# A change to a kernel

A Trainium2 kernel in Tile for eight cores. Each change is traced through the code before it is run; then its result is given, and at the end why.

## The inputs

From the reference program:

~~~python
kernel_name = 'mk_seq_preln_d1_jaxref_r8_d16aee'
_drawn_inputs = setup_float32
def setup_float32(seed: int=0):
    np.random.seed(seed)
    _w = jnp.asarray
    def _L0_attn_setup():
        import jax, jax.numpy as jnp
        import numpy as np
        LN_EPS = 1e-05
        def _phi(x):
            return jax.nn.elu(x) + 1.0
        key = jax.random.key(0)
        ks = jax.random.split(key, 5)
        B, N, D = (4, 1024, 128)
        s = 1.0 / np.sqrt(D)
        return {'H': jax.random.normal(ks[0], (B, N, D), dtype=jnp.float32), 'W_qkv': jax.random.normal(ks[1], (3 * D, D), dtype=jnp.float32) * s, 'b_qkv': jax.random.normal(ks[2], (3 * D,), dtype=jnp.float32) * 0.01, 'W_proj': jax.random.normal(ks[3], (D, D), dtype=jnp.float32) * s, 'b_proj': jax.random.normal(ks[4], (D,), dtype=jnp.float32) * 0.01, 'gamma': jnp.ones((D,), dtype=jnp.float32), 'beta': jnp.zeros((D,), dtype=jnp.float32)}
    _L0_attn_in = _L0_attn_setup()
    def _L0_ffn_setup():
        import jax, jax.numpy as jnp
        import numpy as np
        D_MODEL = 128
        HIDDEN = 512
        N_EXPERTS = 8
        TOP_K = 2
        key = jax.random.key(0)
        k_x, k_r, k_w1, k_w2 = jax.random.split(key, 4)
        x = jax.random.normal(k_x, (2, 128, D_MODEL), dtype=jnp.float32)
        Wr = jax.random.normal(k_r, (D_MODEL, N_EXPERTS), dtype=jnp.float32) * 0.02
        W1 = jax.random.normal(k_w1, (N_EXPERTS, D_MODEL, HIDDEN), dtype=jnp.float32) * 0.02
        W2 = jax.random.normal(k_w2, (N_EXPERTS, HIDDEN, D_MODEL), dtype=jnp.float32) * 0.02
        return {'x': x, 'Wr': Wr, 'W1': W1, 'W2': W2}
    _L0_ffn_in = _L0_ffn_setup()
    _d = {'L0_attn_H': _L0_attn_in['H'], 'L0_attn_W_qkv': _L0_attn_in['W_qkv'], 'L0_attn_b_qkv': _L0_attn_in['b_qkv'], 'L0_attn_W_proj': _L0_attn_in['W_proj'], 'L0_attn_b_proj': _L0_attn_in['b_proj'], 'L0_attn_gamma': _L0_attn_in['gamma'], 'L0_attn_beta': _L0_attn_in['beta'], 'L0_ffn_Wr': _L0_ffn_in['Wr'], 'L0_ffn_W1': _L0_ffn_in['W1'], 'L0_ffn_W2': _L0_ffn_in['W2']}
    _x0 = _d['L0_attn_H']
    _d['L0_attn_H'] = jax.random.normal(jax.random.fold_in(jax.random.key(0), 1), (16, 256, 128), dtype=_x0.dtype)
    del _x0
    return _d
def setup_float32(seed=0):
    import zlib
    import numpy as np
    out = dict(_drawn_inputs(seed))
    spreads = {'L0_attn_gamma': (1.0, 0.2), 'L0_attn_beta': (0.0, 0.1)}
    factors = {'L0_ffn_Wr': 4.756, 'L0_ffn_W1': 4.547, 'L0_ffn_W2': 4.492}
    for name, (base, spread) in spreads.items():
        noise = np.random.default_rng([zlib.crc32(name.encode()), seed]).standard_normal(out[name].shape)
        drawn = base * np.exp(spread * noise) if base else spread * noise
        out[name] = jnp.asarray(drawn.astype(out[name].dtype))
    for name, factor in factors.items():
        out[name] = (out[name] * factor).astype(out[name].dtype)
    return out
def setup_inputs():
    return {k: jnp.asarray(v).astype(jnp.bfloat16) for k, v in setup_float32(0).items()}
~~~

## The kernel

This version passes the check below.

~~~python
import numpy as np
import ml_dtypes
import concourse.tile as tile
import concourse.bass as bass
from concourse import mybir
from concourse.libnrt import PhysicalAddress, get_dma_mask_from_physical, logical_to_physical_core_id
BF = mybir.dt.bfloat16
F32 = mybir.dt.float32
F16 = mybir.dt.float16
I32 = mybir.dt.int32
ALU = mybir.AluOpType
ACT = mybir.ActivationFunctionType
AX = mybir.AxisListType
ET = mybir.EngineType
GROUP = [list(range(8))]
NS = 960
BIG = 12582912.0
def input_shard_spec():
    return {"L0_attn_H": (("core_a", "core_b", "hbm"), None, None)}
def _consts():
    p = np.arange(128)
    ident = np.eye(128)
    cen = ident - 1.0 / 128
    ltri = p[:, None] < p[None, :]
    h_row = p // 8
    h_col = (p // 8 % 4) * 4 + p // 32
    m = h_row[:, None] == h_col[None]
    e = np.arange(8)
    ehx = np.tile(np.concatenate([np.tile(e / 2.0, 4), -0.25 * np.ones(8)])[None], (128, 1))
    cb = np.concatenate([ident, cen, m, ltri, ehx], 1).astype(ml_dtypes.bfloat16)
    sel = np.zeros((128, 128))
    sel[p, p // 64 * 64 + p % 2 * 32 + p % 64 // 2] = 1
    sel = sel.astype(ml_dtypes.bfloat16)
    mha = (p // 8 % 4)[:, None] == np.arange(4)[None]
    slot = p[:, None] + 128 * np.arange(8)[None]
    k = np.arange(7)
    row = np.concatenate([
        64 + 64 * e,
        [0], np.full(8, -BIG - 1),
        (k[:, None] + 6 - e[None]).ravel(),
    ])
    cf = np.concatenate([mha, slot, np.tile(row[None], (128, 1))], 1).astype(np.float32)
    return cb, sel, cf
def kernel(tc, ins, outs):
    nc = tc.nc
    H, Wqkv, bqkv = ins["L0_attn_H"], ins["L0_attn_W_qkv"], ins["L0_attn_b_qkv"]
    Wp, bp = ins["L0_attn_W_proj"], ins["L0_attn_b_proj"]
    gamma, beta = ins["L0_attn_gamma"], ins["L0_attn_beta"]
    Wr, W1, W2 = ins["L0_ffn_Wr"], ins["L0_ffn_W1"], ins["L0_ffn_W2"]
    out = outs[0]
    V, S, G, PE = nc.vector, nc.scalar, nc.gpsimd, nc.tensor
    cb_np, sel_np, cf_np = _consts()
    cbd = nc.inline_tensor(cb_np, name="cbd")
    seld = nc.inline_tensor(sel_np, name="seld")
    cfd = nc.inline_tensor(cf_np, name="cfd")
    with (
        tc.sbuf_pool(name="sb", bufs=1) as sb,
        tc.manual_schedule(engines={ET.PE, ET.SP, ET.Activation, ET.DVE, ET.Pool}),
    ):
        def T(shape, dt, name):
            return sb.tile(shape, dt, name=name)
        S.preload_act_table_set("natural_log_exp_and_others")
        h_sb = T([128, 4, 128], BF, "h_sb")
        for b in range(2):
            nc.sync.dma_start(out=h_sb[b * 64:(b + 1) * 64], in_=H[b].rearrange("(t r) d -> r t d", t=4))
        cb = T([128, 552], BF, "cb")
        nc.sync.dma_start(out=cb[:], in_=cbd[:, :])
        wq_sb = T([128, 3, 128], BF, "wq_sb")
        nc.sync.dma_start(out=wq_sb[:], in_=Wqkv[:, :].rearrange("(s p) c -> p s c", p=128))
        wp_sb = T([128, 128], BF, "wp_sb")
        nc.sync.dma_start(out=wp_sb[:], in_=Wp[:, :])
        wr_sb = T([128, 8], BF, "wr_sb")
        nc.sync.dma_start(out=wr_sb[:], in_=Wr[:, :])
        ga_c = T([128, 1], BF, "ga_c")
        nc.sync.dma_start(out=ga_c[:], in_=gamma[:, None])
        cf = T([128, 85], F32, "cf")
        nc.sync.dma_start(out=cf[:], in_=cfd[:, :])
        be_b = T([128, 128], BF, "be_b")
        nc.sync.dma_start(out=be_b[:], in_=beta[None, :].to_broadcast([128, 128]))
        bp_c = T([128, 1], BF, "bp_c")
        nc.sync.dma_start(out=bp_c[:], in_=bp[:, None])
        be_c = T([128, 1], BF, "be_c")
        nc.sync.dma_start(out=be_c[:], in_=beta[:, None])
        ga_b = T([128, 128], BF, "ga_b")
        nc.sync.dma_start(out=ga_b[:], in_=gamma[None, :].to_broadcast([128, 128]))
        wall = T([128, 2, 8, 512], BF, "wall")
        wo = T([128, 7, 2, 512], BF, "wo")
        sel = T([128, 2, 2, 32], BF, "sel")
        for e, f in ((0, 4), (4, 8)):
            nc.sync.dma_start(out=wall[:, 0, e:f], in_=W1[e:f].rearrange("e p c -> p e c"))
        nc.sync.dma_start(out=sel[:], in_=seld[:, :].rearrange("p (a b c) -> p a b c", a=2, b=2))
        for e, f in ((0, 4), (4, 8)):
            nc.sync.dma_start(out=wall[:, 1, e:f].rearrange("p e (c d) -> p (e c) d", c=4), in_=W2[e:f].rearrange("e (c p) d -> p (e c) d", p=128))
        bqz = T([128, 384], BF, "bqz")
        V.memset(bqz[:], 0.0)
        zw = T([128, 512], BF, "zw")
        V.memset(zw[:], 0.0)
        V.memset(bqz[0:2, 0:256], 1.0)
        onesq = T([128, 128], BF, "onesq")
        V.memset(onesq[:], 1.0)
        ones16 = T([128, 128], F16, "ones16")
        V.memset(ones16[:], 1.0)
        vx = T([128, 4, 132], BF, "vx")
        V.memset(vx[:, :, 128:132], 1.0)
        lg = T([128, 4, 9], F32, "lg")
        V.memset(lg[:], -3e38)
        rst = T([128, 4, 9], F32, "rst")
        V.memset(rst[:], 0.0)
        V.memset(rst[:, :, 0:1], -3e38)
        eps = T([128, 1], F32, "eps")
        V.memset(eps[:], 1e-5)
        mone = T([128, 1], F32, "mone")
        V.memset(mone[:], -1.0)
        mo = T([128, 9], F32, "mo")
        V.memset(mo[:], 7.0)
        xg = T([128, 1024], BF, "xg")
        ysl = T([128, 8, 128], BF, "ysl")
        V.memset(ysl[64:128, 7], 0.0)
        every = [T([128, 8, 256], BF, f"every{a}") for a in range(2)]
        G.dma_start(out=bqz[0:1, 256:384].rearrange("o (hb ha v) -> o hb ha v", hb=4, ha=4),
                    in_=bqkv[256:384].rearrange("(ha hb v) -> hb ha v", hb=4, ha=4)[None])
        G.dma_start(out=bqz[0:1, 0:256], in_=bqkv[None, 0:256])
        ioi = T([128, NS], I32, "ioi")
        G.iota(ioi[:], pattern=[[1, NS]], base=0, channel_multiplier=0)
        iof = T([128, NS], F16, "iof")
        G.tensor_copy(iof[:], ioi[:])
        ident, cen, mask, ltri, ehx = cb[:, 0:128], cb[:, 128:256], cb[:, 256:384], cb[:, 384:512], cb[:, 512:552]
        mha, slot = cf[:, 0:4], cf[:, 4:12]
        thr8, soff, k56 = cf[:, 12:20], cf[:, 20:29], cf[:, 29:85].rearrange("p (k e) -> p k e", k=7)
        pid = nc.partition_id(engines=[ET.SP, ET.Activation, ET.Pool])
        with tc.psum_pool(name="ps", bufs=1) as ps:
            def warm(n, tag, cols=256):
                wm = ps.tile([128, 512], F32, name=f"wm{nc.next_id()}", tag=tag)
                for _ in range(n):
                    PE.matmul(wm[:, 0:cols], lhsT=zw[:, 0:128], rhs=zw[:, 0:cols], start=True, stop=True)
            warm(13, "b1")
            HT_ps = ps.tile([128, 512], BF, name="HT_ps", tag="b2")
            for t in range(4):
                PE.transpose(HT_ps[:, t * 128:(t + 1) * 128], h_sb[:, t], ident)
            k_ps = [ps.tile([128, 2, 128], F32, name=f"k_ps{i}", tag=f"b{6 + i}") for i in range(2)]
            for i in range(2):
                PE.matmul(k_ps[i][:], lhsT=onesq[:], rhs=bqz[:, 128:256].unsqueeze(1).to_broadcast([128, 2, 128]), start=True, stop=False)
            wT_ps = ps.tile([128, 384], BF, name="wT_ps", tag="b1")
            for s in range(3):
                PE.transpose(wT_ps[:, s * 128:(s + 1) * 128], wq_sb[:, s], ident)
            wpz = T([128, 4, 128], BF, "wpz")
            wpv = wp_sb[:].rearrange("e (it ig i2 v) -> e it i2 ig v", it=2, ig=4, i2=2)
            def expand(eng, k):
                o, i = wpz[:, k].rearrange("p (a b c) -> p a b c", a=4, b=4), wpv[:, k // 2, k % 2].unsqueeze(2).to_broadcast([128, 4, 4, 8])
                eng.tensor_copy(o, i)
            st1 = T([128, 4, 6], F32, "st1")
            mv1 = T([128, 4, 2], F32, "mv1")
            r1 = T([128, 4], F32, "r1")
            xn = T([128, 4, 128], BF, "xn")
            for i in range(2):
                sl = slice(2 * i, 2 * i + 2)
                for t in (2 * i, 2 * i + 1):
                    V.bn_stats(st1[:, t], h_sb[:, t])
                for t in (2 * i, 2 * i + 1):
                    V.bn_aggr(mv1[:, t], st1[:, t])
                S.activation(r1[:, sl], mv1[:, sl, 1], ACT.Ln, bias=1e-5)
                S.activation(r1[:, sl], r1[:, sl], ACT.Exp, scale=-0.5)
            for k in range(4):
                expand(G, k)
            HT = T([128, 512], BF, "HT")
            for t in range(4):
                V.tensor_scalar(xn[:, t], h_sb[:, t], mv1[:, t, 0:1], r1[:, t:t + 1], op0=ALU.subtract, op1=ALU.mult)
            wT = T([128, 384], BF, "wT")
            S.copy(wT[:, 0:256], wT_ps[:, 0:256])
            S.copy(
                wT[:, 256:384].rearrange("p (hb ha v) -> p ha hb v", hb=4, ha=4),
                wT_ps[:, 256:384].rearrange("p (ha hb v) -> p ha hb v", hb=4, ha=4),
            )
            wc_ps = ps.tile([128, 8], F32, name="wc_ps", tag="b4")
            PE.matmul(wc_ps[:], lhsT=cen, rhs=wr_sb[:], start=True, stop=True)
            wrc = T([128, 8], F32, "wrc")
            S.copy(wrc[:], wc_ps[:])
            wz1_ps = ps.tile([128, 4, 128], F32, name="wz1_ps", tag="b0")
            wzb = T([128, 4, 128], BF, "wzb")
            gaf = T([128, 1], F32, "gaf")
            G.tensor_copy(gaf[:], ga_c[:])
            gm9 = T([128, 9], F32, "gm9")
            G.tensor_scalar(gm9[:, 8:9], gaf[:], 1.0 / 128, None, op0=ALU.mult)
            G.tensor_scalar(gm9[:, 0:8], wrc[:], gaf[:], None, op0=ALU.mult)
            gmb = T([128, 9], BF, "gmb")
            G.tensor_copy(gmb[:], gm9[:])
            gml = T([128, 9], BF, "gml")
            G.tensor_tensor(gml[:], gm9[:], gmb[:], op=ALU.subtract)
            wrh = T([128, 8], BF, "wrh")
            G.tensor_copy(wrh[:], wrc[:])
            wrl = T([128, 8], BF, "wrl")
            G.tensor_tensor(wrl[:], wrc[:], wrh[:], op=ALU.subtract)
            q1 = T([128, 4], F32, "q1")
            G.tensor_scalar(q1[:], r1[:], 1.0, None, op0=ALU.add)
            xT_ps = [ps.tile([128, 256], BF, name=f"xT_ps{i}", tag=f"b{5 - i}") for i in range(2)]
            xT = T([128, 512], BF, "xT")
            for t in range(2):
                PE.transpose(xT_ps[0][:, t * 128:(t + 1) * 128], xn[:, t], ident)
            for k in range(4):
                PE.matmul(wz1_ps[:, k], lhsT=wpz[:, k], rhs=cen, start=True, stop=True)
            for t in range(2):
                PE.transpose(xT_ps[1][:, t * 128:(t + 1) * 128], xn[:, 2 + t], ident)
            S.copy(xT[:, 0:256], xT_ps[0][:])
            V.tensor_copy(xT[:, 256:512], xT_ps[1][:])
            S.copy(wzb[:], wz1_ps[:])
            ek = T([128, 4, 128], BF, "ek")
            kk = T([128, 4, 128], BF, "kk")
            for t in range(4):
                PE.matmul(k_ps[t // 2][:, t % 2], lhsT=xT[:, t * 128:(t + 1) * 128], rhs=wT[:, 128:256], start=False, stop=t % 2 == 1)
            xv = xT[:].rearrange("p (t b r i) -> p b i t r", t=4, b=2, r=4)
            q_ps = [ps.tile([128, 256], F32, name=f"q_ps{b}", tag=f"b{1 - b}") for b in range(2)]
            for b in range(2):
                PE.matmul(q_ps[b][:], lhsT=bqz[:, 0:128], rhs=onesq[:].unsqueeze(1).to_broadcast([128, 2, 128]), start=True, stop=False)
                PE.matmul(q_ps[b][:], lhsT=wT[:, 0:128], rhs=xv[:, b], start=False, stop=True)
            R_ps = ps.tile([128, 9], F32, name="R_ps", tag="b4")
            PE.matmul(R_ps[:], lhsT=cen, rhs=gmb[:], start=True, stop=False)
            PE.matmul(R_ps[:], lhsT=cen, rhs=gml[:], start=False, stop=True)
            Rf = T([128, 9], F32, "Rf")
            Rb = T([128, 9], BF, "Rb")
            Rl = T([128, 9], BF, "Rl")
            v_ps = ps.tile([128, 4, 128], F32, name="v_ps", tag="b3")
            PE.matmul(v_ps[:], lhsT=onesq[:], rhs=bqz[:, 256:384].unsqueeze(1).to_broadcast([128, 4, 128]), start=True, stop=False)
            for t in range(4):
                PE.matmul(v_ps[:, t], lhsT=xT[:, t * 128:(t + 1) * 128], rhs=wT[:, 256:384], start=False, stop=t == 3)
            bsum = T([128, 1], F32, "bsum")
            V.tensor_reduce(bsum[:], be_b[:], axis=AX.X, op=ALU.add)
            wz1 = T([128, 4, 4, 128], BF, "wz1")
            wz3 = T([128, 4, 2, 4, 9], BF, "wz3")
            def masked(dst, src, ha):
                V.tensor_scalar(dst[:, ha], src, mha[:, ha:ha + 1], None, op0=ALU.mult)
            masked(wz1, wzb[:], 2)
            eqq = T([128, 512], BF, "eqq")
            qT = T([128, 512], BF, "qT")
            for i in range(2):
                sl = slice(2 * i, 2 * i + 2)
                S.activation(ek[:, sl], k_ps[i][:], ACT.Exp, bias=-1.0)
                V.scalar_tensor_tensor(kk[:, sl], k_ps[i][:], 1.0, ek[:, sl], op0=ALU.max, op1=ALU.min)
            for b in range(2):
                sl = slice(b * 256, b * 256 + 256)
                S.activation(eqq[:, sl], q_ps[b][:], ACT.Exp, bias=-1.0)
            S.copy(vx[:, :, 0:128], v_ps[:])
            S.copy(Rf[:], R_ps[:])
            S.copy(Rb[:], R_ps[:])
            g_ps = [ps.tile([128, 132], F32, name=f"g_ps{b}", tag=f"b{5 - b}") for b in range(2)]
            k1_ps = [ps.tile([128, 1], F32, name=f"k1_ps{b}", tag=f"b{6 + b}") for b in range(2)]
            for t in range(4):
                for b in range(2):
                    PE.matmul(k1_ps[b][:], lhsT=kk[b * 64:(b + 1) * 64, t], rhs=vx[b * 64:(b + 1) * 64, t, 128:129], start=t == 0, stop=t == 3)
            mhab = T([128, 4], BF, "mhab")
            G.tensor_copy(mhab[:], mha)
            G.tensor_tensor(wz1[:, 0], wzb[:], mhab[:, 0:1].unsqueeze(2).to_broadcast([128, 4, 128]), op=ALU.mult)
            kden = T([128, 2, 128], BF, "kden")
            kvbd = T([128, 2, 128], BF, "kvbd")
            for b in range(2):
                sl = slice(b * 256, b * 256 + 256)
                V.scalar_tensor_tensor(qT[:, sl], q_ps[b][:], 1.0, eqq[:, sl], op0=ALU.max, op1=ALU.min)
                V.tensor_scalar(kden[:, b], mask, k1_ps[b][:], None, op0=ALU.mult)
            D_ps = [ps.tile([128, 4, 4, 16], F32, name=f"D_ps{b}", tag=("b6", "b1")[b]) for b in range(2)]
            U_ps = [ps.tile([128, 4, 4, 16], F32, name=f"U_ps{b}", tag=("b7", "b3")[b]) for b in range(2)]
            rinv = T([128, 2, 2, 128], F32, "rinv")
            oT = T([128, 4, 2, 64], BF, "oT")
            qv = qT[:].rearrange("p (b it ig i2 j) -> p b ig it i2 j", b=2, it=2, ig=4, i2=2)
            def heads(dst, w_, b):
                for hb in range(4):
                    for ig in range(4):
                        PE.matmul(dst[b][ig * 32:ig * 32 + 32, :, hb, :].rearrange("p (a c) j -> p a c j", a=2), lhsT=w_[:, b, hb * 32:hb * 32 + 32],
                                  rhs=qv[:, b, ig], start=True, stop=True)
            def flat(x, its):
                return x[:, its.start * 2:its.stop * 2].rearrange("p k hb j -> p k (hb j)")
            both = slice(0, 2)
            heads(D_ps, kden, 0)
            for t in range(4):
                for b in range(2):
                    PE.matmul(g_ps[b][:, 0:128], lhsT=kk[b * 64:(b + 1) * 64, t], rhs=vx[b * 64:(b + 1) * 64, t, 0:128], start=t == 0, stop=t == 3)
            heads(D_ps, kden, 1)
            G.tensor_tensor(Rl[:], Rf[:], Rb[:], op=ALU.subtract)
            def rv(b, its):
                return rinv[:, b, its].rearrange("p i (k c) -> p (i k) c", k=2)
            S.activation(rv(0, both), flat(D_ps[0], both), ACT.Ln)
            S.activation(rv(0, both), rv(0, both), ACT.Exp, scale=-1.0)
            S.activation(rv(1, both), flat(D_ps[1], both), ACT.Ln)
            for it in range(2):
                S.activation(rv(1, slice(it, it + 1)), rv(1, slice(it, it + 1)), ACT.Exp, scale=-1.0)
            for b in range(2):
                V.tensor_tensor(kvbd[:, b], g_ps[b][:, 0:128], mask, op=ALU.mult)
            wz3_ps = ps.tile([128, 4, 9], F32, name="wz3_ps", tag="b6")
            for k in range(4):
                PE.matmul(wz3_ps[:, k], lhsT=wpz[:, k], rhs=Rb[:], start=True, stop=False)
                PE.matmul(wz3_ps[:, k], lhsT=wpz[:, k], rhs=Rl[:], start=False, stop=True)
            heads(U_ps, kvbd, 0)
            P1 = [(ps.tile([128, len(ts), 128], F32, name=f"P1{ts[0]}", tag=tag), ts) for tag, ts in (("b0", [0]), ("b5", [1]), ("b4", [2, 3]))]
            P3 = ps.tile([128, 4, 9], F32, name="P3", tag="b1")
            bpl = bp_c[:].to_broadcast([128, 128])
            d, ts = P1[0]
            PE.matmul(d[:], lhsT=bpl, rhs=cen.unsqueeze(1).to_broadcast([128, len(ts), 128]), start=True, stop=False)
            heads(U_ps, kvbd, 1)
            for d, ts in P1[1:]:
                PE.matmul(d[:], lhsT=bpl, rhs=cen.unsqueeze(1).to_broadcast([128, len(ts), 128]), start=True, stop=False)
            for n, r in enumerate((Rb[:], Rl[:])):
                PE.matmul(P3[:], lhsT=bpl, rhs=r.unsqueeze(1).to_broadcast([128, 4, 9]), start=n == 0, stop=False)
            lgb = T([128, 4, 8], F32, "lgb")
            wz3b = T([128, 2, 36], BF, "wz3b")
            V.tensor_copy(wz3b[:, 0], wz3_ps[:].rearrange("p k c -> p (k c)"))
            masked(wz1, wzb[:], 3)
            V.tensor_tensor(wz3b[:, 1], wz3_ps[:].rearrange("p k c -> p (k c)"), wz3b[:, 0], op=ALU.subtract)
            for b, its in ((0, both), (1, slice(0, 1)), (1, slice(1, 2))):
                V.scalar_tensor_tensor(oT[:, its.start * 2:its.stop * 2, b], rv(b, its), 1e6, flat(U_ps[b], its), op0=ALU.min, op1=ALU.mult)
            masked(wz1, wzb[:], 1)
            for a in range(4):
                S.activation(wz3[:, a].rearrange("p l k c -> p (l k c)"), wz3b[:].rearrange("p l c -> p (l c)"), ACT.Copy, scale=mha[:, a:a + 1])
            S.copy(HT[:], HT_ps[:])
            for i, ks in ((2, (0, 1)), (0, (0, 1)), (2, (2, 3)), (0, (2, 3)), (1, (0, 1, 2, 3))):
                d, ts = P1[i]
                for k in ks:
                    PE.matmul(d[:], lhsT=oT[:, k].rearrange("p b c -> p (b c)"), rhs=wz1[:, ts[0]:ts[-1] + 1, k], start=False, stop=k == 3)
            lb_ps = ps.tile([128, 5, 8], F32, name="lb_ps", tag="b2")
            for t in range(4):
                for n, r in enumerate((wrh, wrl)):
                    PE.matmul(lb_ps[:, t], lhsT=HT[:, t * 128:(t + 1) * 128], rhs=r[:], start=n == 0, stop=n == 1)
            for n, r in enumerate((wrh, wrl)):
                PE.matmul(lb_ps[:, 4], lhsT=be_c[:].to_broadcast([128, 128]), rhs=r[:], start=n == 0, stop=n == 1)
            base = T([128, 4, 128], F32, "base")
            G.tensor_tensor(base[:], h_sb[:], q1[:].unsqueeze(2).to_broadcast([128, 4, 128]), op=ALU.mult)
            mr = T([128, 4], F32, "mr")
            G.tensor_tensor(mr[:], mv1[:, :, 0], r1[:], op=ALU.mult)
            G.tensor_tensor(base[:], base[:], mr[:].unsqueeze(2).to_broadcast([128, 4, 128]), op=ALU.subtract)
            G.tensor_tensor(base[:], base[:], be_b[:].unsqueeze(1).to_broadcast([128, 4, 128]), op=ALU.add)
            bmean = T([128, 1], F32, "bmean")
            G.tensor_scalar(bmean[:], bsum[:], 1.0 / 128, None, op0=ALU.mult)
            mub = T([128, 4], F32, "mub")
            G.tensor_scalar(mub[:], mv1[:, :, 0], bmean[:], None, op0=ALU.add)
            st2 = T([128, 2, 6], F32, "st2")
            mv2 = T([128, 4, 2], F32, "mv2")
            junk = T([128, 4, 129], BF, "junk")
            r2 = T([128, 4], F32, "r2")
            g1 = T([128, 4, 128], F32, "g1")
            for t in range(2):
                V.bn_stats(st2[:, t], P1[2][0][:, t])
            for t in range(2):
                V.bn_aggr(mv2[:, 2 + t], st2[:, t])
            V.tensor_tensor(lgb[:], lb_ps[:, 0:4], q1[:].unsqueeze(2).to_broadcast([128, 4, 8]), op=ALU.mult)
            warm(2, "b6")
            for hl in range(2):
                for k in range(4):
                    PE.matmul(P3[:], lhsT=oT[:, k].rearrange("p b c -> p (b c)"), rhs=wz3[:, :, hl, k], start=False, stop=hl == 1 and k == 3)
            for t in range(2):
                S.activation(junk[:, t, 0:128], P1[t][0][:, 0], ACT.Square, scale=128 ** -0.5, accum_out=mv2[:, t, 1:2])
            S.activation(r2[:], mv2[:, :, 1], ACT.Ln, bias=1e-5)
            S.activation(r2[:], r2[:], ACT.Exp, scale=-0.5)
            def gammas(i):
                d, ts = P1[i]
                V.tensor_tensor(g1[:, ts[0]:ts[-1] + 1], d[:], ga_b[:].unsqueeze(1).to_broadcast([128, len(ts), 128]), op=ALU.mult)
            gammas(2)
            V.tensor_tensor(lgb[:], lgb[:], lb_ps[:, 4].unsqueeze(1).to_broadcast([128, 4, 8]), op=ALU.add)
            gammas(0)
            lgv = lg[:, :, 1:9]
            V.tensor_tensor(lgv, P3[:, :, 0:8], r2[:].unsqueeze(2).to_broadcast([128, 4, 8]), op=ALU.mult)
            mu = T([128, 4], F32, "mu")
            V.tensor_tensor(mu[:], P3[:, :, 8], r2[:], op=ALU.mult)
            V.tensor_tensor(lgv, lgv, lgb[:], op=ALU.add)
            gammas(1)
            seen = T([128, 4, 9], F32, "seen")
            V.tensor_tensor_scan(seen[:].rearrange("p a b -> p (a b)"), rst[:].rearrange("p a b -> p (a b)"), lg[:].rearrange("p a b -> p (a b)"), 0.0, op0=ALU.add, op1=ALU.max)
            xs = T([128, 4, 128], F32, "xs")
            V.scalar_tensor_tensor(xs[:, 3], g1[:, 3], r2[:, 3:4], base[:, 3], op0=ALU.mult, op1=ALU.add)
            m1 = seen[:, :, 8]
            eq = T([128, 4, 9], F32, "eq")
            V.tensor_tensor(eq[:], seen[:], m1.unsqueeze(2).to_broadcast([128, 4, 9]), op=ALU.is_equal)
            oh = T([128, 4, 8], BF, "oh")
            V.tensor_tensor(oh[:], eq[:, :, 1:9], eq[:, :, 0:8], op=ALU.subtract)
            t1 = T([128, 128], F32, "t1")
            xm = T([128, 4, 128], F32, "xm")
            xc = T([128, 4, 128], BF, "xc")
            ss3 = T([128, 4], F32, "ss3")
            r3 = T([128, 4], F32, "r3")
            me = T([128, 4], F32, "me")
            S.activation(t1[:], g1[:, 2], ACT.Copy, scale=r2[:, 2:3])
            G.tensor_tensor(xs[:, 2], t1[:], base[:, 2], op=ALU.add)
            for t in (0, 1):
                V.scalar_tensor_tensor(xs[:, t], g1[:, t], r2[:, t:t + 1], base[:, t], op0=ALU.mult, op1=ALU.add)
            G.tensor_tensor(mu[:], mu[:], mub[:], op=ALU.add)
            G.tensor_tensor(me[:], mu[:], mu[:], op=ALU.mult)
            X = T([128, 2, 2, 128], F32, "X")
            xd = tc.dram_tile([2, 4, 64, 128], F32, name="xd")
            for b in range(2):
                nc.sync.dma_start(out=xd[b].rearrange("t r d -> r t d"), in_=xs[b * 64:b * 64 + 64])
            G.tensor_tensor(xm[:, 2:4], xs[:, 2:4], mu[:, 2:4].unsqueeze(2).to_broadcast([128, 2, 128]), op=ALU.subtract)
            for t in (3, 2, 0, 1):
                S.activation(junk[:, t, 0:128], xs[:, t], ACT.Square, scale=128 ** -0.5, accum_out=ss3[:, t:t + 1])
            G.tensor_tensor(ss3[:], ss3[:], me[:], op=ALU.subtract)
            G.tensor_tensor(xm[:, 0:2], xs[:, 0:2], mu[:, 0:2].unsqueeze(2).to_broadcast([128, 2, 128]), op=ALU.subtract)
            S.activation(r3[:], ss3[:], ACT.Ln, bias=1e-5)
            S.activation(r3[:], r3[:], ACT.Exp, scale=-0.5)
            for t in (2, 3):
                S.activation(xc[:, t], xm[:, t], ACT.Copy, scale=r3[:, t:t + 1])
        with tc.psum_pool(name="fps", bufs=1, reuse_waits="tile") as fp:
            def warm(n, tag, cols=256):
                wm = fp.tile([128, 512], F32, name=f"wm{nc.next_id()}", tag=tag)
                for _ in range(n):
                    PE.matmul(wm[:, 0:cols], lhsT=zw[:, 0:128], rhs=zw[:, 0:cols], start=True, stop=True)
            warm(8, "rk")
            rk = fp.tile([128, 5, 8], F32, name="rk", tag="rk")
            PE.matmul(rk[:].rearrange("p a b -> p (a b)"), lhsT=onesq[:], rhs=ehx, start=True, stop=False)
            for u in range(4):
                PE.matmul(rk[:, u + 1:5], lhsT=onesq[:], rhs=oh[:, u].unsqueeze(1).to_broadcast([128, 4 - u, 8]), start=False, stop=False)
            PE.matmul(rk[:, 0:4], lhsT=ltri, rhs=oh[:], start=False, stop=True)
            warm(8, "pr")
            V.tensor_scalar(mo[:, 1:9], rk[:, 4], 0.9985 / 64, BIG, op0=ALU.mult, op1=ALU.add)
            ge = T([128, 4, 8], F32, "ge")
            V.tensor_tensor(ge[:], rk[:, 0:4], thr8.unsqueeze(1).to_broadcast([128, 4, 8]), op=ALU.is_ge)
            cum = T([128, 9], F32, "cum")
            V.tensor_tensor_scan(cum[:], soff, mo[:], 0.0, op0=ALU.add, op1=ALU.add)
            V.tensor_tensor(ge[:], ge[:], oh[:], op=ALU.mult)
            ro = T([128, 4, 16], F32, "ro")
            V.tensor_tensor(ro[:, :, 0:8], rk[:, 0:4], oh[:], op=ALU.mult)
            V.scalar_tensor_tensor(ro[:, :, 8:16], cum[:, 0:8].unsqueeze(1).to_broadcast([128, 4, 8]), 64.0, ge[:], op0=ALU.mult, op1=ALU.mult)
            le = T([128, 7, 8], F32, "le")
            V.tensor_tensor(le[:], cum[:, 1:9].unsqueeze(1).to_broadcast([128, 7, 8]), k56, op=ALU.is_le)
            pos = T([128, 4], F32, "pos")
            V.tensor_reduce(pos[:], ro[:], axis=AX.X, op=ALU.add)
            pos16 = T([128, 4], F16, "pos16")
            G.tensor_copy(pos16[:], pos[:])
            posd = tc.dram_tile([4, 128], F16, name="posd")
            nc.sync.dma_start(out=posd[:].rearrange("t p -> p t"), in_=pos16[:])
            G.tensor_tensor(xc[:, 0:2], xm[:, 0:2], r3[:, 0:2].unsqueeze(2).to_broadcast([128, 2, 128]), op=ALU.mult)
            S.preload_act_table_set("gelu_and_others")
            P_ = [T([128, NS], BF, f"P{t}") for t in range(4)]
            part = (slice(0, 256), slice(256, 512), slice(512, 768), slice(768, NS))
            xg_ps = [fp.tile([128, p_.stop - p_.start], F32, name=f"xg_ps{i}", tag=("x0", "x1", "y0", "pr")[i]) for i, p_ in enumerate(part)]
            def w(layer, tl, c):
                return wall[:, layer, tl, c * 128:c * 128 + 128] if tl < 8 else wo[:, tl - 8, layer, c * 128:c * 128 + 128]
            h_ps, hT = {}, {}
            def layer1(pr):
                n = 2 if pr < 7 else 1
                h_ps[pr] = fp.tile([128, 4, 128], F32, name=f"h_ps{pr}", tag={2: "sp", 5: "x0", 6: "rk", 7: "sp"}.get(pr, "h"), bufs=1 if pr in (2, 5, 6, 7) else 2)
                hT[pr] = T([128, 4, 128], BF, f"hT{pr}")
                for q in range(n):
                    for c in range(4):
                        PE.matmul(h_ps[pr][:, c, q * 64:q * 64 + 64], lhsT=w(0, 2 * pr + q, c), rhs=xg[:, pr * 128 + q * 64:pr * 128 + q * 64 + 64], start=True, stop=True)
                S.activation(hT[pr][:, :, 0:64 * n], h_ps[pr][:, :, 0:64 * n], ACT.Gelu)
            def layer2(pr0):
                ys = [fp.tile([128, 2 if pr0 < 6 else 1, 128], F32, name=f"y_ps{pr0}{i}", tag="h" if i else ("x1", "y0", "pr", "x1")[pr0 // 2], bufs=1 + i) for i in range(1 if pr0 < 6 else 2)]
                for i, pr in enumerate((pr0, pr0 + 1)):
                    n = 2 if pr < 7 else 1
                    y = ys[0][:, i] if pr0 < 6 else ys[i][:, 0]
                    for c in range(4):
                        for q in range(n):
                            PE.matmul(y[q * 64:q * 64 + 64], lhsT=hT[pr][:, c, q * 64:q * 64 + 64], rhs=w(1, 2 * pr + q, c), start=c == 0, stop=c == 3)
                if pr0 < 4:
                    V.tensor_copy(ysl[:, pr0:pr0 + 2], ys[0][:])
                elif pr0 < 6:
                    S.copy(ysl[:, pr0:pr0 + 2], ys[0][:])
                else:
                    S.copy(ysl[:, 6], ys[0][:, 0])
                    S.copy(ysl[0:64, 7], ys[1][0:64, 0])
            def scatter(i, ts=(2, 3, 0, 1)):
                sp = part[i] if i < 2 else slice(512, NS)
                for t in ts:
                    V.tensor_scalar(P_[t][:, sp], iof[:, sp], pos[:, t:t + 1], None, op0=ALU.is_equal)
            def gather(i, ts):
                for t in ts:
                    PE.matmul(xg_ps[i][:], lhsT=xc[:, t], rhs=P_[t][:, part[i]], start=t == 2, stop=t == 1)
            def slots(eng, i, lo, hi):
                (eng.copy if eng is S else eng.tensor_copy)(xg[:, lo:hi], xg_ps[i][:, lo - part[i].start:hi - part[i].start])
            PT = [T([128, 512], BF, f"PT{s}") for s in range(8)]
            def perm(eng, pr, bs=slice(0, 2)):
                eng.tensor_scalar(PT[pr][:].rearrange("q (b t r) -> q b t r", b=2, t=4)[:, bs], prow[:].rearrange("q (t b r) -> q b t r", t=4, b=2)[:, bs], slot[:, pr:pr + 1], None, op0=ALU.is_equal)
            def unsort(prs, a, ss=(0, 1)):
                for s in ss:
                    for pr in prs:
                        PE.matmul(out_ps[2 * a + s][:], lhsT=PT[pr][:, a * 256 + s:a * 256 + 256:2], rhs=ysl[:, pr], start=pr == 0, stop=pr == 7)
            scatter(0, (2, 3))
            eoff = T([128, 7], F32, "eoff")
            V.tensor_reduce(eoff[:], le[:], axis=AX.X, op=ALU.add)
            scatter(0, (0,))
            eoi = T([128, 7], I32, "eoi")
            V.tensor_scalar(eoi[:], eoff[:], 7.0, None, op0=ALU.min)
            scatter(0, (1,))
            prow = T([128, 512], F16, "prow")
            for k in (0, 2, 1, 3):
                if k == 2:
                    reg = nc.sync.value_load(eoi[0:1, k:k + 1], min_val=0, max_val=7)
                    nc.sync.dma_start(out=wo[:, k].unsqueeze(2), in_=wall[:, :, bass.ds(reg, 1)])
                    nc.sync.dma_start(out=prow[:], in_=posd[:].rearrange("t p -> (t p)")[None, :].to_broadcast([128, 512]))
                else:
                    reg = G.value_load(eoi[0:1, k:k + 1], min_val=0, max_val=7)
                    G.tensor_copy(wo[:, k].unsqueeze(2), wall[:, :, bass.ds(reg, 1)])
            nc.sync.dma_start(out=X[:].rearrange("p b s d -> p b (s d)"), in_=xd[:].rearrange("b t (x s) d -> (t x) b (s d)", s=2))
            scatter(1, (2, 3, 0))
            gather(0, (2, 3, 0, 1))
            slots(V, 0, 0, 128)
            slots(V, 0, 128, 256)
            scatter(1, (1,))
            gather(1, (2, 3, 0))
            layer1(0)
            gather(1, (1,))
            slots(S, 1, 256, 512)
            layer1(1)
            scatter(2)
            _, regs = nc.values_load_multi_w_load_instructions(eoi[0:1, 4:7], engines=[ET.DVE], min_val=0, max_val=7)
            def own(k):
                V.tensor_copy(wo[:, k].unsqueeze(2), wall[:, :, bass.ds(regs[k - 4], 1)])
            for t in (2, 3, 0):
                gather(2, (t,))
                gather(3, (t,))
            gather(2, (1,))
            layer1(2)
            slots(V, 2, 512, 640)
            slots(V, 2, 640, 768)
            gather(3, (1,))
            slots(S, 3, 768, 960)
            layer1(3)
            lg2 = T([128, 4, 8], F32, "lg2")
            m2 = T([128, 4], F32, "m2")
            z = T([128, 4], F32, "z")
            zb = T([128, 4], BF, "zb")
            zp = T([128, 4], F32, "zp")
            zs = T([128, 4, 4, 32], BF, "zs")
            own(4)
            own(5)
            layer1(4)
            layer1(5)
            own(6)
            layer1(6)
            layer1(7)
            V.scalar_tensor_tensor(lg2[:], oh[:], -1e30, lgv, op0=ALU.mult, op1=ALU.add)
            perm(V, 0)
            V.tensor_reduce(m2[:], lg2[:], axis=AX.X, op=ALU.max)
            perm(V, 1)
            V.tensor_tensor(z[:], m1, m2[:], op=ALU.subtract)
            perm(V, 2)
            V.tensor_tensor(z[:], z[:], r3[:], op=ALU.mult)
            S.activation(z[:], z[:], ACT.Tanh, scale=0.5)
            perm(G, 7)
            G.tensor_scalar(zb[:], z[:], 0.5, 0.5, op0=ALU.mult, op1=ALU.add)
            G.tensor_tensor(zs[:], sel[:].rearrange("p a b x -> p (a b) x").unsqueeze(2).to_broadcast([128, 4, 4, 32]), zb[:].unsqueeze(1).unsqueeze(3).to_broadcast([128, 4, 4, 32]), op=ALU.mult)
            layer2(0)
            perm(V, 3, slice(0, 1))
            perm(V, 4, slice(0, 1))
            layer2(2)
            perm(V, 5, slice(0, 1))
            perm(V, 6, slice(0, 1))
            layer2(4)
            for pr in range(3, 7):
                perm(V, pr, slice(1, 2))
            layer2(6)
            out_ps = [fp.tile([128, 128], F32, name=f"out_ps{t}", tag=g) for t, g in enumerate(("rk", "x0", "sp", "y0"))]
            zp_ps = fp.tile([128, 4], F32, name="zp_ps", tag="pr")
            unsort(range(6), 0)
            for k in range(4):
                PE.matmul(zp_ps[:, k:k + 1], lhsT=zs[:, k].rearrange("p t x -> p (t x)"), rhs=onesq[:, 0:1], start=True, stop=True)
            S.copy(zp[:], zp_ps[:])
            unsort((6,), 0)
            unsort((7,), 0)
            unsort(range(8), 1)
            res = [T([128, 2, 128], BF, f"res{a}") for a in range(2)]
            for k in range(4):
                V.scalar_tensor_tensor(res[k // 2][:, k % 2], out_ps[k][:], zp[:, k:k + 1], X[:, k // 2, k % 2], op0=ALU.mult, op1=ALU.add)
            pieces = [(0, (0, 2)), (0, (2, 4)), (0, (4, 6)), (0, (6, 8)), (1, (0, 4)), (1, (4, 6)), (1, (6, 8))]
            with tc.collective(replica_groups=GROUP, shared_outs=[e[:] for e in every], sems=len(pieces)) as cc:
                for arm in tc.SwitchCoreId([ET.Pool], n=256):
                    rank = arm.logical % 8
                    me = arm.pa.phys
                    route = []
                    for r in range(8):
                        src = logical_to_physical_core_id(arm.logical - rank + r, arm.node_id_4, trn_type="TRN2")
                        dst = logical_to_physical_core_id(arm.logical - rank, arm.node_id_4, trn_type="TRN2")
                        route.append((src, dst, get_dma_mask_from_physical(src, dst)))
                    src, dst, mask = route[rank]
                    assert src == me, (src, me)
                    to = PhysicalAddress.from_phys(dst, node_id=arm.node_id_4)
                    for k, (b, who) in enumerate(pieces):
                        n = 256 if rank else 16
                        if rank in range(*who):
                            cc.remote_dma(every[b][:, rank, 0:n], res[b][:].rearrange("p s d -> p (s d)")[:, 0:n], remote_sem=cc.sems[k],
                                          pid=to.pnc, routing_id=to.rid, dma_engine_mask=mask)
                    if rank == 0:
                        for k, (b, who) in enumerate(pieces):
                            cc.wait_inc(cc.sems[k], sum(bin(route[r][2]).count("1") for r in range(*who)), acquire=[every[b][:, max(who[0], 1):who[1]]])
            ov = out.rearrange("(r b) (y s) d -> b y r (s d)", r=8, b=2, s=2)
            with tc.If(pid == 0):
                for b, eng in ((0, nc.scalar), (1, nc.gpsimd)):
                    eng.dma_start(out=ov[b, :, 0], in_=res[b][:].rearrange("p s d -> p (s d)"))
                for b, who in pieces:
                    r = slice(max(who[0], 1), who[1])
                    nc.sync.dma_start(out=ov[b, :, r], in_=every[b][:, r])
~~~

## The check

Each version is built for the chip and then run in the instruction-level simulator with its race detector on. The run must end, and the outputs must be finite and agree with the reference within bounds. A version can fail by a data race, a semaphore race, a deadlock, NaN or inf, wrong values, a read of memory that it has not written, or a refusal by the build. The simulator fills memory that was never written with NaN and refuses most reads of bytes that still belong to an earlier tile. Tile gives a tile its slot at its first write; tiles of one tag take their slots in the order in which the code first writes them, while other ready work may be reordered; a deadlock over slots is found when the kernel is built. The race detector takes semaphore waits and drains, with what follows from them, as order. Queue order serves between TensorE's matmuls and transposes, except in the row-tile case below; on another engine it does not order a compute instruction's write after an earlier compute instruction's read, whatever the distance. It also counts as data races, when nothing orders them, two engines on one PSUM bank and 32-partition quadrant, reads included; two matmuls from different row tiles of one tiling mode into one bank and quadrant; and two Pool instructions in which different Q7 cores both read or both write the same 16 partitions, the cores being counted from each operand's start partition. A wait on an engine's compute instruction covers its earlier compute instructions. Most reads of SBUF or PSUM bytes last written under another tensor's name are refused, padding included.

## Change 1, to the kernel above

~~~diff
--- before.py
+++ after.py
@@ -109,6 +109,8 @@
         V.memset(rst[:, :, 0:1], -3e38)
         eps = T([128, 1], F32, "eps")
         V.memset(eps[:], 1e-5)
+        mhalf = T([128, 4], F32, "mhalf")
+        V.memset(mhalf[:], -0.5)
         mone = T([128, 1], F32, "mone")
         V.memset(mone[:], -1.0)
         mo = T([128, 9], F32, "mo")
@@ -313,6 +315,9 @@
                 d, ts = P1[i]
                 for k in ks:
                     PE.matmul(d[:], lhsT=oT[:, k].rearrange("p b c -> p (b c)"), rhs=wz1[:, ts[0]:ts[-1] + 1, k], start=False, stop=k == 3)
+            for hl in range(2):
+                for k in range(4):
+                    PE.matmul(P3[:], lhsT=oT[:, k].rearrange("p b c -> p (b c)"), rhs=wz3[:, :, hl, k], start=False, stop=hl == 1 and k == 3)
             lb_ps = ps.tile([128, 5, 8], F32, name="lb_ps", tag="b2")
             for t in range(4):
                 for n, r in enumerate((wrh, wrl)):
@@ -325,10 +330,6 @@
             G.tensor_tensor(mr[:], mv1[:, :, 0], r1[:], op=ALU.mult)
             G.tensor_tensor(base[:], base[:], mr[:].unsqueeze(2).to_broadcast([128, 4, 128]), op=ALU.subtract)
             G.tensor_tensor(base[:], base[:], be_b[:].unsqueeze(1).to_broadcast([128, 4, 128]), op=ALU.add)
-            bmean = T([128, 1], F32, "bmean")
-            G.tensor_scalar(bmean[:], bsum[:], 1.0 / 128, None, op0=ALU.mult)
-            mub = T([128, 4], F32, "mub")
-            G.tensor_scalar(mub[:], mv1[:, :, 0], bmean[:], None, op0=ALU.add)
             st2 = T([128, 2, 6], F32, "st2")
             mv2 = T([128, 4, 2], F32, "mv2")
             junk = T([128, 4, 129], BF, "junk")
@@ -338,61 +339,52 @@
                 V.bn_stats(st2[:, t], P1[2][0][:, t])
             for t in range(2):
                 V.bn_aggr(mv2[:, 2 + t], st2[:, t])
-            V.tensor_tensor(lgb[:], lb_ps[:, 0:4], q1[:].unsqueeze(2).to_broadcast([128, 4, 8]), op=ALU.mult)
             warm(2, "b6")
-            for hl in range(2):
-                for k in range(4):
-                    PE.matmul(P3[:], lhsT=oT[:, k].rearrange("p b c -> p (b c)"), rhs=wz3[:, :, hl, k], start=False, stop=hl == 1 and k == 3)
             for t in range(2):
                 S.activation(junk[:, t, 0:128], P1[t][0][:, 0], ACT.Square, scale=128 ** -0.5, accum_out=mv2[:, t, 1:2])
-            S.activation(r2[:], mv2[:, :, 1], ACT.Ln, bias=1e-5)
-            S.activation(r2[:], r2[:], ACT.Exp, scale=-0.5)
+            S.preload_act_table_set("gelu_and_others")
+            G.tensor_scalar(r2[:], mv2[:, :, 1], 1e-5, None, op0=ALU.add)
+            G.tensor_tensor(r2[:], r2[:], mhalf[:], op=ALU.pow)
             def gammas(i):
                 d, ts = P1[i]
                 V.tensor_tensor(g1[:, ts[0]:ts[-1] + 1], d[:], ga_b[:].unsqueeze(1).to_broadcast([128, len(ts), 128]), op=ALU.mult)
             gammas(2)
-            V.tensor_tensor(lgb[:], lgb[:], lb_ps[:, 4].unsqueeze(1).to_broadcast([128, 4, 8]), op=ALU.add)
-            gammas(0)
+            V.tensor_tensor(lgb[:], lb_ps[:, 0:4], q1[:].unsqueeze(2).to_broadcast([128, 4, 8]), op=ALU.mult)
             lgv = lg[:, :, 1:9]
             V.tensor_tensor(lgv, P3[:, :, 0:8], r2[:].unsqueeze(2).to_broadcast([128, 4, 8]), op=ALU.mult)
+            V.tensor_tensor(lgb[:], lgb[:], lb_ps[:, 4].unsqueeze(1).to_broadcast([128, 4, 8]), op=ALU.add)
             mu = T([128, 4], F32, "mu")
             V.tensor_tensor(mu[:], P3[:, :, 8], r2[:], op=ALU.mult)
             V.tensor_tensor(lgv, lgv, lgb[:], op=ALU.add)
-            gammas(1)
             seen = T([128, 4, 9], F32, "seen")
             V.tensor_tensor_scan(seen[:].rearrange("p a b -> p (a b)"), rst[:].rearrange("p a b -> p (a b)"), lg[:].rearrange("p a b -> p (a b)"), 0.0, op0=ALU.add, op1=ALU.max)
             xs = T([128, 4, 128], F32, "xs")
-            V.scalar_tensor_tensor(xs[:, 3], g1[:, 3], r2[:, 3:4], base[:, 3], op0=ALU.mult, op1=ALU.add)
             m1 = seen[:, :, 8]
             eq = T([128, 4, 9], F32, "eq")
             V.tensor_tensor(eq[:], seen[:], m1.unsqueeze(2).to_broadcast([128, 4, 9]), op=ALU.is_equal)
             oh = T([128, 4, 8], BF, "oh")
             V.tensor_tensor(oh[:], eq[:, :, 1:9], eq[:, :, 0:8], op=ALU.subtract)
-            t1 = T([128, 128], F32, "t1")
+            t1 = T([128, 2, 128], F32, "t1")
             xm = T([128, 4, 128], F32, "xm")
             xc = T([128, 4, 128], BF, "xc")
             ss3 = T([128, 4], F32, "ss3")
             r3 = T([128, 4], F32, "r3")
             me = T([128, 4], F32, "me")
-            S.activation(t1[:], g1[:, 2], ACT.Copy, scale=r2[:, 2:3])
-            G.tensor_tensor(xs[:, 2], t1[:], base[:, 2], op=ALU.add)
-            for t in (0, 1):
-                V.scalar_tensor_tensor(xs[:, t], g1[:, t], r2[:, t:t + 1], base[:, t], op0=ALU.mult, op1=ALU.add)
+            G.tensor_tensor(t1[:, 0], g1[:, 2], r2[:, 2:3].to_broadcast([128, 128]), op=ALU.mult)
+            S.activation(t1[:, 1], g1[:, 3], ACT.Copy, scale=r2[:, 3:4])
+            G.tensor_tensor(xs[:, 2], t1[:, 0], base[:, 2], op=ALU.add)
+            G.tensor_tensor(xs[:, 3], t1[:, 1], base[:, 3], op=ALU.add)
+            bmean = T([128, 1], F32, "bmean")
+            G.tensor_scalar(bmean[:], bsum[:], 1.0 / 128, None, op0=ALU.mult)
+            mub = T([128, 4], F32, "mub")
+            G.tensor_scalar(mub[:], mv1[:, :, 0], bmean[:], None, op0=ALU.add)
             G.tensor_tensor(mu[:], mu[:], mub[:], op=ALU.add)
             G.tensor_tensor(me[:], mu[:], mu[:], op=ALU.mult)
+            G.tensor_scalar(me[:], me[:], -1e-5, None, op0=ALU.add)
+            gammas(0)
+            def residual(t):
+                V.scalar_tensor_tensor(xs[:, t], g1[:, t], r2[:, t:t + 1], base[:, t], op0=ALU.mult, op1=ALU.add)
             X = T([128, 2, 2, 128], F32, "X")
-            xd = tc.dram_tile([2, 4, 64, 128], F32, name="xd")
-            for b in range(2):
-                nc.sync.dma_start(out=xd[b].rearrange("t r d -> r t d"), in_=xs[b * 64:b * 64 + 64])
-            G.tensor_tensor(xm[:, 2:4], xs[:, 2:4], mu[:, 2:4].unsqueeze(2).to_broadcast([128, 2, 128]), op=ALU.subtract)
-            for t in (3, 2, 0, 1):
-                S.activation(junk[:, t, 0:128], xs[:, t], ACT.Square, scale=128 ** -0.5, accum_out=ss3[:, t:t + 1])
-            G.tensor_tensor(ss3[:], ss3[:], me[:], op=ALU.subtract)
-            G.tensor_tensor(xm[:, 0:2], xs[:, 0:2], mu[:, 0:2].unsqueeze(2).to_broadcast([128, 2, 128]), op=ALU.subtract)
-            S.activation(r3[:], ss3[:], ACT.Ln, bias=1e-5)
-            S.activation(r3[:], r3[:], ACT.Exp, scale=-0.5)
-            for t in (2, 3):
-                S.activation(xc[:, t], xm[:, t], ACT.Copy, scale=r3[:, t:t + 1])
         with tc.psum_pool(name="fps", bufs=1, reuse_waits="tile") as fp:
             def warm(n, tag, cols=256):
                 wm = fp.tile([128, 512], F32, name=f"wm{nc.next_id()}", tag=tag)
@@ -408,9 +400,12 @@
             V.tensor_scalar(mo[:, 1:9], rk[:, 4], 0.9985 / 64, BIG, op0=ALU.mult, op1=ALU.add)
             ge = T([128, 4, 8], F32, "ge")
             V.tensor_tensor(ge[:], rk[:, 0:4], thr8.unsqueeze(1).to_broadcast([128, 4, 8]), op=ALU.is_ge)
+            residual(0)
             cum = T([128, 9], F32, "cum")
             V.tensor_tensor_scan(cum[:], soff, mo[:], 0.0, op0=ALU.add, op1=ALU.add)
+            gammas(1)
             V.tensor_tensor(ge[:], ge[:], oh[:], op=ALU.mult)
+            residual(1)
             ro = T([128, 4, 16], F32, "ro")
             V.tensor_tensor(ro[:, :, 0:8], rk[:, 0:4], oh[:], op=ALU.mult)
             V.scalar_tensor_tensor(ro[:, :, 8:16], cum[:, 0:8].unsqueeze(1).to_broadcast([128, 4, 8]), 64.0, ge[:], op0=ALU.mult, op1=ALU.mult)
@@ -418,12 +413,23 @@
             V.tensor_tensor(le[:], cum[:, 1:9].unsqueeze(1).to_broadcast([128, 7, 8]), k56, op=ALU.is_le)
             pos = T([128, 4], F32, "pos")
             V.tensor_reduce(pos[:], ro[:], axis=AX.X, op=ALU.add)
+            xd = tc.dram_tile([2, 4, 64, 128], F32, name="xd")
+            for b in range(2):
+                nc.sync.dma_start(out=xd[b].rearrange("t r d -> r t d"), in_=xs[b * 64:b * 64 + 64])
+            G.tensor_tensor(xm[:, 2:4], xs[:, 2:4], mu[:, 2:4].unsqueeze(2).to_broadcast([128, 2, 128]), op=ALU.subtract)
+            for t in (2, 3, 0, 1):
+                S.activation(junk[:, t, 0:128], xs[:, t], ACT.Square, scale=128 ** -0.5, accum_out=ss3[:, t:t + 1])
+            G.tensor_tensor(ss3[:], ss3[:], me[:], op=ALU.subtract)
+            G.tensor_tensor(r3[:], ss3[:], mhalf[:], op=ALU.pow)
+            G.tensor_tensor(xm[:, 0:2], xs[:, 0:2], mu[:, 0:2].unsqueeze(2).to_broadcast([128, 2, 128]), op=ALU.subtract)
+            for t in (2, 3):
+                S.activation(xc[:, t], xm[:, t], ACT.Copy, scale=r3[:, t:t + 1])
             pos16 = T([128, 4], F16, "pos16")
-            G.tensor_copy(pos16[:], pos[:])
+            V.tensor_copy(pos16[:], pos[:])
             posd = tc.dram_tile([4, 128], F16, name="posd")
             nc.sync.dma_start(out=posd[:].rearrange("t p -> p t"), in_=pos16[:])
-            G.tensor_tensor(xc[:, 0:2], xm[:, 0:2], r3[:, 0:2].unsqueeze(2).to_broadcast([128, 2, 128]), op=ALU.mult)
-            S.preload_act_table_set("gelu_and_others")
+            for t in (0, 1):
+                S.activation(xc[:, t], xm[:, t], ACT.Copy, scale=r3[:, t:t + 1])
             P_ = [T([128, NS], BF, f"P{t}") for t in range(4)]
             part = (slice(0, 256), slice(256, 512), slice(512, 768), slice(768, NS))
             xg_ps = [fp.tile([128, p_.stop - p_.start], F32, name=f"xg_ps{i}", tag=("x0", "x1", "y0", "pr")[i]) for i, p_ in enumerate(part)]
@@ -474,7 +480,7 @@
             V.tensor_reduce(eoff[:], le[:], axis=AX.X, op=ALU.add)
             scatter(0, (0,))
             eoi = T([128, 7], I32, "eoi")
-            V.tensor_scalar(eoi[:], eoff[:], 7.0, None, op0=ALU.min)
+            G.tensor_scalar(eoi[:], eoff[:], 7.0, None, op0=ALU.min)
             scatter(0, (1,))
             prow = T([128, 512], F16, "prow")
             for k in (0, 2, 1, 3):
@@ -488,8 +494,8 @@
             nc.sync.dma_start(out=X[:].rearrange("p b s d -> p b (s d)"), in_=xd[:].rearrange("b t (x s) d -> (t x) b (s d)", s=2))
             scatter(1, (2, 3, 0))
             gather(0, (2, 3, 0, 1))
-            slots(V, 0, 0, 128)
-            slots(V, 0, 128, 256)
+            slots(S, 0, 0, 128)
+            slots(S, 0, 128, 256)
             scatter(1, (1,))
             gather(1, (2, 3, 0))
             layer1(0)
~~~

### Trace

1. Hunks, in order.
- `mhalf`, [128,4] F32, is added and set to -0.5 by V.
- The eight P3 matmuls (tag b1) move before `lb_ps` (tag b2).
- `bmean` and `mub` move later on Pool.
- `r2` becomes Pool add and pow, and the gelu preload moves before it.
- `lgb` work is reordered.
- `t1` grows to [128,2,128], and tiles 2 and 3 of `xs` go through Pool and S.
- `me` gains -1e-5.
- `gammas(0)` moves to the end of the `ps` block. `gammas(1)` and `residual(0/1)` move into the `fps` block.
- `xd`, `xm`, `ss3`, `r3` and `xc` move into `fps`, with `r3` by Pool pow.
- `pos16` goes to V, `xc[:,0:2]` to S, `eoi` to Pool, and `slots(…,0,…)` to S.

2. Is `mhalf` written before it is read? `V.memset(mhalf[:], -0.5)` sits in the setup, and the first reader is `G.tensor_tensor(r2[:], r2[:], mhalf[:], op=ALU.pow)`. Same name, full [128,4]. Closed. All three operands are SBUF F32 of shape [128,4], so the rule that GpSimd cannot touch PSUM is met. The Trainium skill does not say whether Pool's tensor_tensor has pow; that stays a small uncertainty.

3. Does r2 hold the same values? `mv2[:, 2+t]` comes from bn_aggr on V. `mv2[:, t, 1:2]` for t = 0, 1 comes from Square with accum_out on S. Pool reads only `mv2[:, :, 1]`, so the unwritten column 0 of rows 0 and 1 is never touched. The result is (var+1e-5)^-0.5, which equals exp(-0.5·ln(var+1e-5)). The base is positive. The in-place second Pool instruction uses the same partitions and cores, and Tile orders the pair by its tracked dependency.

4. P3 moved up: are its operands ready? `wz3[:, a]` is written by four S activations above the P1 loop, and `oT` by V above that. P3's group was opened by `start=n == 0` on the bias matmul. P3 has tag b1, while P1 has b0, b5, b4 and `lb_ps` has b2: separate banks, so no first_mm clears another open group. The last matmul, hl=1 k=3, closes it. PE now waits for wz3 before `lb_ps`, which needs HT, and `S.copy(HT[:], HT_ps[:])` comes after wz3 on S. No loop of waits arises.

5. Which activations follow the earlier preload of `gelu_and_others`? Ln and Exp for r2 and r3 are both removed, and the rinv ones are far earlier on S. What follows on S is Square, Copy, Gelu and the final Tanh. Tanh already ran under that set. Square and Copy now run there too. The Trainium skill says cheap functions such as copy appear in every set, and lists square among the 1-ULP functions. The skill also says that a load is put before any activation needing one, so a miss would cost time only.

6. `lgb`: V multiplies `lb_ps[:, 0:4]` by q1, writes lgv from P3 and r2, adds `lb_ps[:, 4]`, then adds lgb to lgv. The same sum results, and every producer is above. `mu` is P3 column 8 times r2 on V, then Pool adds `mub`. `mub` is now written just before, from `bsum`, which V reduced early. Order holds.

7. `t1[:, 0]` is Pool's g1[:,2]·r2[:,2] and `t1[:, 1]` is S's g1[:,3]·r2[:,3]. `gammas(2)` wrote g1[:, 2:4], before both. Pool adds base into xs[:,2] and xs[:,3]. All SBUF. Rows 0 and 1 of xs come from `residual(0)` and `residual(1)`, both called before the `xd` DMA. residual(0) needs g1[:,0] from `gammas(0)`, which is above; residual(1) needs g1[:,1] from `gammas(1)`, called two lines earlier. No unwritten row.

8. Variance: `me` = mu² - 1e-5 and ss3 - me = E[x²] - mu² + 1e-5. Then pow -0.5 gives the former r3. The epsilon enters once, and `me` has no other reader. The accumulators ss3[:, t] are written for t = 2, 3, 0, 1, all four columns, before Pool subtracts.

9. `gammas(1)` reads `P1[1][0]`, a `ps` tile with tag b5, after the `ps` block has been left and after `rk` and `pr` of `fps` are first written. Could its bank already be overwritten, or could a cycle form? The danger is rk landing on b5: rk's first write would wait for gammas(1), which stands on V behind `mo`, a reader of rk. That would be a cycle.

10. Take banks in order of first write for `ps`: b1, b2, b6, b7, b4, b0, b5, b3, which places b5 seventh. For `fps` the order is rk, pr, x0, x1, then others, so rk would fall on b1 and pr on b2. In that layout rk waits on P3, whose last reader is `mu`, and pr waits on `lb_ps`; both end inside `ps`. By tag name, b5 would be sixth, and again neither rk nor pr. The printed lines do not fix the placement, nor whether the builder objects to a tile used after its pool's block. `reuse_waits="tile"` suggests waits per tile rather than per pool.

11. If b5 goes to a later tile, is the overwrite ordered? The first later PE writes are `gather(0, …)`, whose rhs is `P_[t]` from `scatter` on V. scatter stands after gammas(1) on V, and a wait on an engine's compute instruction covers its earlier compute instructions. h tiles follow `gather(0, …)`. So the read of P1[1] is complete before any such write.

12. Even if pr took b5, gammas(1) needs rk only through V's earlier instructions, and the rk matmuls precede `warm(8, "pr")` on PE. A wait there would be no cycle, provided it is emitted.

13. `eoi` on Pool: eoff is an integer count, min 7.0, converted to I32 exactly. Readers are `value_load` on G and SP and the DVE loads of `eoi[0:1, 4:7]`, all after it. The DVE loads trail scatter(2), so V does not wait on itself. `pos16` on V follows `pos` on V, and the `posd` DMA follows.

14. `slots(S, 0, 0, 128)` reads xg_ps[0] in PSUM, legal for ScalarE, after gather(0) stops at t = 1. S first writes xc[:,0:2], which gather(0) needs, earlier in its queue. No inversion. The x0 bank is rewritten by h_ps[5], far behind S's read.

15. Space: mhalf and the larger t1 add well under 1 KiB; no sum is needed.

16. Weighing: values and order close throughout. The riskiest access is gammas(1)'s read of P1[1] after its block. On the likely layout the `scatter` → `gather(0)` dependency closes it, with a slot cycle or a builder refusal as the residual danger. The forecast is a pass, with that doubt.

Verdict before the run: it passes the check (chance of passing: 64 in 100).

### Result

The version deadlocked.

~~~text
concourse.bass_interp.DeadlockException: Deadlock detected!
Core 0, ins I-533, BassTilePoolBoundary (release boundary of pool ps) from kernel.py::133 deadlocked waiting for instruction I-570, InstTensorTensor from kernel.py::350 to complete in instruction I-533
Core 0, ins I-533, BassTilePoolBoundary (release boundary of pool ps) from kernel.py::133 deadlocked waiting for instruction I-1796, BassTileRelease from test.py::541 to start in instruction I-533
Core 0, ins I-534, BassTilePoolBoundary (alloc boundary of pool fps) from kernel.py::388 deadlocked waiting for instruction I-533, BassTilePoolBoundary (release boundary of pool ps) from kernel.py::133 to start in instruction I-534
Core 0, ins I-539, InstMatmult from kernel.py::392 deadlocked waiting for instruction I-534, BassTilePoolBoundary (alloc boundary of pool fps) from kernel.py::388 to complete in instruction I-539
Core 0, ins I-540, InstMatmult from kernel.py::392 deadlocked waiting for instruction I-534, BassTilePoolBoundary (alloc boundary of pool fps) from kernel.py::388 to complete in instruction I-540
Core 0, ins I-540, InstMatmult from kernel.py::392 deadlocked waiting for instruction I-539, InstMatmult from kernel.py::392 to start in instruction I-540
Core 0, ins I-541, InstMatmult from kernel.py::392 deadlocked waiting for instruction I-540, InstMatmult from kernel.py::392 to start in instruction I-541
Core 0, ins I-542, InstMatmult from kernel.py::392 deadlocked waiting for instruction I-534, BassTilePoolBoundary 
~~~

## Trying a fix

The first line says that I-533, the release boundary of pool ps, waits for I-570, a tensor_tensor from kernel.py::350, the line inside `gammas`. I-534, the alloc boundary of pool fps, waits for I-533, and the matmuls I-539 and I-540 on fps wait for I-534. The change placed `gammas(1)`, which reads `P1[1]` of pool ps, in the fps block, on V behind `V.tensor_scalar(mo[:, 1:9], rk[:, 4], ...)`. That reader needs the rk matmuls, so the ring closes. Step 9 feared this ring only for rk landing on b5, and step 12 dismissed it; the boundary waits whichever bank is used. The last read of every ps tile has to stand before the fps block. `gammas(1)` is the only late one: both `residual` calls read SBUF. The message is cut.

~~~diff
--- before.py
+++ after.py
@@ -383,4 +383,5 @@
             G.tensor_scalar(me[:], me[:], -1e-5, None, op0=ALU.add)
             gammas(0)
+            gammas(1)
             def residual(t):
                 V.scalar_tensor_tensor(xs[:, t], g1[:, t], r2[:, t:t + 1], base[:, t], op0=ALU.mult, op1=ALU.add)
@@ -404,5 +405,4 @@
             cum = T([128, 9], F32, "cum")
             V.tensor_tensor_scan(cum[:], soff, mo[:], 0.0, op0=ALU.add, op1=ALU.add)
-            gammas(1)
             V.tensor_tensor(ge[:], ge[:], oh[:], op=ALU.mult)
             residual(1)
~~~

`gammas(1)` now stands on V before `mo`, and needs only `P1[1]` and `ga_b`, so the ps boundary can release before the rk matmuls. `g1[:, 1]` is still written before `residual(1)`, and no tile or byte is added. What remains is what the deadlock may have hidden: pow on Pool, rounding in the routing, and the new S and Pool orders around `r3` and `slots`. Their dependencies close by reading, so a pass is likely. Chance of passing: 84 in 100.

The patched version passed the check.

The run confirms the ring through the `ps` boundary and that moving `gammas(1)` breaks it; the pow on Pool and the new S and Pool orders around `r3` and `slots` pass too. The patch's two hunks are one move, and nothing was run on a chip. Two sentences of the try need correcting. Its rule that the last read of every `ps` tile has to stand before the `fps` block is too strict: the read only must not wait, through its operands or its engine's queue, for a write into `fps`. And step 12 dismissed the ring only for `pr` on b5; it was step 10 that set `rk` on b5 aside. The patch cures the fault. It gives up placing that multiply between `cum` and `ge`; its old place before `seen` would also lie inside the block.

## Why change 1 failed

A pool's release boundary waits for the last use of its tiles, and the first writes of the next pool on its bytes wait for that boundary, as the message states for `ps` and `fps`. So no read of a `ps` tile may depend on a write into `fps`. Before the change `gammas(1)` stood inside the `ps` block, ahead of `seen`, and every reader of a `ps` tile preceded the boundary.

On a chip. The build stops while the instructions are being ordered, so no program exists and nothing reaches a chip.

The trace in hindsight. Step 9 asked the right question, and even drew the cycle through V behind `mo`, but made it depend on `rk` landing on b5. Step 10 then leaned on slot layout and on "suggests waits per tile rather than per pool". That reading of `reuse_waits="tile"` was assumed, and the boundaries hold whole pools.

Step 11's order by `scatter` never gets to matter, since no matmul into `fps` starts, so step 16's claim that order closes throughout is false too. Step 12's "A wait there would be no cycle" fails as well: the `rk` matmuls wait at the same boundary.

Step 10 also miscounted. `xT_ps[0]` (b5) is first written before `wz1_ps` (b0), so b5 is sixth by first write and b0 seventh. The miscount has no part in the deadlock.

To carry over. When a change moves a read of a PSUM tile past the end of its pool's block, check whether it waits, through its operands or behind an earlier instruction on its engine, for a write into the next pool: the first pool's release waits for that read whatever the bank, as this message shows even with `reuse_waits="tile"`.
